# A change to a kernel

A Trainium2 kernel in raw Bass. Each change is traced through the code before it is run; then its result is given, and at the end why.

## The inputs

From the reference program:

~~~python
kernel_name = 'mk_vit_tower_cls_d2_tok_img1024_r4_8c9fb9'
~~~

The reference program's inputs, by name, type and shape:

~~~text
x: float32 [64, 3, 96, 96]
cls_tok: float32 [1, 1, 256]
L0_tok_W: float32 [256, 768]
L0_tok_b: float32 [256]
L0_tok_cls_token: float32 [1, 1, 256]
L0_tok_pos_embedding: float32 [1, 37, 256]
L0_attn_Wq: float32 [256, 256]
L0_attn_Wk: float32 [256, 256]
L0_attn_Wv: float32 [256, 256]
L0_attn_Wo: float32 [256, 256]
L0_ffn_Wr: float32 [256, 8]
L0_ffn_br: float32 [8]
L0_ffn_W1: float32 [8, 256, 1024]
L0_ffn_b1: float32 [8, 1024]
L0_ffn_W2: float32 [8, 1024, 256]
L0_ffn_b2: float32 [8, 256]
L1_attn_Wq: float32 [256, 256]
L1_attn_Wk: float32 [256, 256]
L1_attn_Wv: float32 [256, 256]
L1_attn_Wgamma: float32 [256, 16]
L1_attn_Wf: float32 [256, 16]
L1_attn_Wg1: float32 [256, 16]
L1_attn_Wg2: float32 [16, 256]
L1_attn_Wo: float32 [256, 256]
L1_attn_norm_w: float32 [256]
L1_ffn_W1: float32 [1024, 256]
L1_ffn_b1: float32 [1024]
L1_ffn_W2: float32 [256, 1024]
L1_ffn_b2: float32 [256]
~~~

## The kernel

This version passes the check below. Parts that the changes do not touch are left out, as marked.

~~~python
from contextlib import ExitStack, contextmanager
from itertools import count
import numpy as np
import concourse.bass as bass
from concourse import mybir
F32 = mybir.dt.float32
F32R = mybir.dt.float32r
BF16 = mybir.dt.bfloat16
ALU = mybir.AluOpType
ACT = mybir.ActivationFunctionType
AX = mybir.AxisListType
P = 128
IMAGES = 64
# ... lines 14 to 27 left out
CHUNKS = 8
CB = IMAGES // CHUNKS
CT = CB * SEQ
CP = CB * PATCHES
IP = CB // 2
# ... lines 33 to 60 left out
def layer_norm_turn(nc, bank, RES, STD, MV, XN, XH, XL, ident, name, loads=(), splits=(),
                    prepare=None, pool_first=None, pool_work=None):
# ... lines 63 to 150 left out
        self.nc, self.bank, self.ident = nc, bank, ident
# ... lines 152 to 215 left out
def add_product_and_stats(nc, bank, RES, BN, MV, OH, OL, wh, wl, name, pool_work=None):
# ... lines 217 to 254 left out
        psum = whole.enter_context(nc.psum_tensor("bank", [P, 8, 512], F32))
        bank = [psum[:, i, :] for i in range(8)]
# ... lines 257 to 278 left out
def front_stage(nc, sb, bank, ins, RES, BN, MV, STD, XN, XH, XL, ident, identb, hmask, att):
    def tiles(c):
        return [t for t in range(TILES) if c * CT < (t + 1) * P <= (c + 1) * CT]
    with ExitStack() as ctx:
# ... lines 283 to 296 left out
        with stage(nc, *pieces, *rings, "table_in", "ident_in", "small_in", "att_in", "table_ready", "cls_ready",
# ... lines 298 to 330 left out
            def _(pe):
                def project(c, m):
                    if c >= 1:
                        pe.wait_ge(added, HALVES * (c - 1) + m + 1)
                    for k in range(KP):
                        if m == 0:
                            if c == 0:
                                pe.wait_ge(w_lo, k + 1)
                            pe.wait_ge(x_lo, KP * c + k + 1)
                        ms = slice(m * P, (m + 1) * P)
                        for n, (left, right) in enumerate(split_products(
                                wh[:, k, ms], wl[:, k, ms], XHI[c % 2][:, k, :], XLO[c % 2][:, k, :])):
                            mm = nc.tensor.matmul(bank[m][:, 0:CP], left, right,
                                                  start=(k == 0 and n == 0), stop=(k == KP - 1 and n == 2))
                    mm.then_inc(product, 1)
# ... lines 346 to 364 left out
                for c in range(CHUNKS + 2):
                    if c < CHUNKS:
                        project(c, 0)
                    for t in tiles(c - 1):
                        turn_tokens(c - 1, t)
                    if c < CHUNKS:
                        project(c, 1)
# ... lines 372 to 421 left out
            def _(dve):
# ... lines 423 to 428 left out
                def add_table(c, m):
                    dve.wait_ge(product, HALVES * c + m + 1)
                    tokens = ET[:, m, c * CT:(c + 1) * CT].rearrange("p (b s) -> p b s", b=CB)
                    nc.vector.tensor_tensor(tokens[:, :, 2:SEQ], bank[m][:, 0:CP].rearrange("p (b s) -> p b s", b=CB),
                                            spread(table[:, m, 2:SEQ], 1, CB), ALU.add).then_inc(added, 1)
# ... lines 434 to 500 left out
def attention_buffers(sb, ctx):
    b = dict(wh=sb(ctx, "att_wh", [P, 5, HALVES, D], F32R), wl=sb(ctx, "att_wl", [P, 5, HALVES, D], F32R),
             cos=sb(ctx, "cos", [P, SEQ]), sin=sb(ctx, "sin", [P, SEQ]), causal=sb(ctx, "causal", [P, SEQ], BF16),
             emask=sb(ctx, "in_pair", [P, 2]),
             SH=[sb(ctx, f"chunk_hi{i}", [P, HALVES, CB, PAD], F32R) for i in range(2)],
             SL=[sb(ctx, f"chunk_lo{i}", [P, HALVES, CB, PAD], F32R) for i in range(2)],
             QT=[sb(ctx, f"q_t{i}", [P, HALVES, CB, PAD]) for i in range(2)])
    b["zeroed"] = [t[:].bitcast(F32) for t in b["SH"] + b["SL"]] + [t[:] for t in b["QT"]]
    return b
def softmax_attention(nc, sb, psum, bank, xh_c, xl_c, ident, identb, b):
    with ExitStack() as ctx:
        b["RC"] = sb(ctx, "rope_cos", [P, 2, CB, SEQ])
        b["RS"] = sb(ctx, "rope_sin", [P, 2, CB, SEQ])
        b["KT"] = sb(ctx, "k_t", [P, HALVES, CB, SEQ])
        b["PR"] = sb(ctx, "probs", [P, 2, HEADS, PAD])
        b["VB"] = [sb(ctx, f"v_pairs{i}", [P, CB, PAIRS, 2 * HD]) for i in range(2)]
# ... lines 517 to 520 left out
        b["KX"] = [sb(ctx, f"k_in_pair{i}", [P, HALVES, CB, 2, SEQ]) for i in range(2)]
        attention_pipeline(nc, psum, bank, xh_c, xl_c, ident, identb, b["emask"], b)
def attention_pipeline(nc, psum, bank, xh_c, xl_c, ident, identb, emask, b):
# ... lines 524 to 535 left out
    with stage(nc, "in_hi", "in_lo", "proj", "roped_c", "roped_s", "roped", "k_wide_0", "k_wide_1",
               "v_proj", "v_out", "scores", "maxed", "shifted", "exped", "summed", "inverted",
               "normed", "p_turned", "p_out", "out_t", "out_hi", "out_lo", "zeroed") as (
            block, in_hi, in_lo, proj, roped_c, roped_s, roped, k_wide_0, k_wide_1,
            v_proj, v_out, scores, maxed, shifted, exped, summed, inverted,
            normed, p_turned, p_out, out_t, out_hi, out_lo, zeroed):
        @block.tensor
        def _(pe):
            def project(k, n):
                if n >= 2:
                    pe.wait_ge(roped_c if n % 2 == 0 else roped_s, IP * k + n // 2)
                elif k >= 1:
                    pe.wait_ge(v_out, 4 * (IP * k - 1 + n))
                tensor, m = jobs[n]
                passes = [x for h in range(HALVES) for x in split_products(
                    wh[:, tensor, h, m * P:(m + 1) * P], wl[:, tensor, h, m * P:(m + 1) * P],
                    xh_c[:, h, k, :], xl_c[:, h, k, :])]
                for i, (left, right) in enumerate(passes):
                    mm = nc.tensor.matmul(bank[6 + n % 2][:, 0:CT], left, right,
                                          start=(i == 0), stop=(i == len(passes) - 1))
                mm.then_inc(proj, 1)
            def values(k, p):
# ... lines 558 to 562 left out
                else:
                    pe.wait_ge(v_out, 4 * (IP * k + p - 1))
# ... lines 565 to 604 left out
            def attend(n):
                c, p = n // IP, n % IP
                if p == 0:
                    pe.wait_ge(v_out, 4 * IP * (c + 1))
# ... lines 609 to 617 left out
            def dense(k, d):
                if k >= CHUNKS:
                    return
                if d < JOBS:
                    project(k, d)
# ... lines 623 to 637 left out
        def _(dve):
            def low_in(k):
                if k >= 2:
                    dve.wait_ge(v_proj, IP * (k - 1))
                for m in range(HALVES):
                    nc.vector.tensor_copy(SL[k % 2][:, m, :, 0:SEQ], xl_c[:, m, k, :].bitcast(F32).rearrange(
                        "p (b s) -> p b s", b=CB)).then_inc(in_lo, 1)
            def rope(k, d):
# ... lines 646 to 652 left out
                nc.vector.tensor_tensor(part[:, r % 2], bank[6 + d % 2][:, 0:CT].rearrange("p (b s) -> p b s", b=CB),
                                        spread(angle[:, :], 1, CB), ALU.mult).then_inc(done, 1)
# ... lines 655 to 699 left out
        def _(act):
            def high_in(k):
                if k >= 2:
                    act.wait_ge(v_proj, IP * (k - 1))
                for m in range(HALVES):
                    nc.scalar.activation(SH[k % 2][:, m, :, 0:SEQ], xh_c[:, m, k, :].bitcast(F32).rearrange(
                        "p (b s) -> p b s", b=CB), ACT.Copy).then_inc(in_hi, 1)
# ... lines 707 to 724 left out
            def values_out(k, d):
# ... lines 726 to 731 left out
                for s in range(2):
                    v4 = bank[6 + p % 2][half(s), 0:D].rearrange("p (g e d) -> p g e d", e=2, d=HD)
                    for e in range(2):
                        nc.scalar.activation(VB[k % 2][half(e), 2 * p + s, :, e * HD:(e + 1) * HD],
                                             v4[:, :, e, :], ACT.Copy).then_inc(v_out, 1)
# ... lines 737 to 1134 left out
        after = sb(ctx, "after", [P, P], F32R)
# ... lines 1136 to 1205 left out
def output_tail(nc, bank, ins, RES, BN, MV, STD, XN, XH, XL, ident, identr, G1, wg2s, woh, wol,
# ... lines 1207 to 1213 left out
    with stage(nc, "f_loaded", "eps_set", "ones_set", "abs_sum", "f_sum", "scale", "cut", "is_up", "is_down", "tern",
# ... lines 1215 to 1249 left out
        def _(pe):
# ... lines 1251 to 1282 left out
            def project(t):
                pe.wait_ge(lo_1, t + 1)
                if t < 2:
                    pe.wait_ge(y_ready, LEAD + t)
                else:
                    pe.wait_ge(summed, t - 1)
                passes = [x for k in range(HALVES) for x in split_products(
                    XH[:, k, cols(t)], XL[:, k, cols(t)], woh[:, k, :], wol[:, k, :])]
                for n, (left, right) in enumerate(passes):
                    mm = nc.tensor.matmul(bank[6 + t % 2][:, 0:D], left, right,
                                          start=(n == 0), stop=(n == len(passes) - 1))
                mm.then_inc(product, 1)
# ... lines 1295 to 1367 left out
            for j in range(TILES + 3):
# ... lines 1369 to 1371 left out
                if 0 <= j - 1 < TILES:
                    project(j - 1)
# ... lines 1374 to 1547 left out
                measured(t)
            magnitude(0)
            measured(7)
            measured(8)
            gated_stats(LEAD - 1)
            gated_aggregate(LEAD - 2)
            gated_aggregate(LEAD - 1)
            inverses(0)
            for i in range(2):
                whole_out(i, 0)
                whole_out(i, 1)
            magnitude(1)
            for j in range(TILES + 5):
                if 0 <= j - 1 < TILES:
                    low_gated(j - 1)
                if j == 2:
                    for i in range(2):
                        low_out(i, 0)
                        low_out(i, 1)
                if j == 3:
                    scales()
                if 0 <= j - 3 < TILES:
                    inverse(j - 3)
                gated(j + LEAD)
                if 0 <= j - 4 < TILES:
                    low_sum(j - 4)
                if 0 <= j - 2 < TILES:
                    add(j - 2)
                gated_stats(j + LEAD)
                if 0 <= j - 2 < TILES:
                    sum_stats(j - 2)
                gated_aggregate(j + LEAD)
                if 0 <= j - 2 < TILES:
                    sum_aggregate(j - 2)
                if j in (6, 11):
                    inverses(1 if j == 6 else 2)
        @block.gpsimd
        def _(pool):
            pool.wait_ge(cut, 2)
            for i in range(2):
                for q in range(PARTS):
                    n, qs = i * PARTS + q, slice(q * D, (q + 1) * D)
                    if i:
                        pool.wait_ge(ternary, n - PARTS + 1)
                    nc.gpsimd.tensor_scalar(up[:, qs], flat[i][:, qs], S[:, 2, i:i + 1], None, ALU.is_gt).then_inc(ups, 1)
                    nc.gpsimd.tensor_scalar(down[:, qs], flat[i][:, qs], S[:, 3, i:i + 1], None,
                                            ALU.is_lt).then_inc(downs, 1)
# ... lines 1595 to 1601 stand in the diff
DECAYS = 4
KINDS = D + 2 * HEADS
T_BATCHES = (range(0, 8), range(8, 16), range(16, HALF))
def solve_buffers(sb, ctx):
    return {
        "PA1": sb(ctx, "qk_and_ak1", [P, IP, HEADS, 2, SEQ], side="right"),
        "VH1": sb(ctx, "values1", [P, IP, HEADS, HD], side="right"),
        "GZ": sb(ctx, "step_scale", [P, 3, IP, HEADS], side="right"),
        "RX": sb(ctx, "u1_then_rest", [P, LANES, HD], side="right"),
        "OW": sb(ctx, "out_whole", [P, 2, 2, HALVES, 2, SEQ], side="right"),
        "TS": sb(ctx, "inverse_t", [P, LANES * HALF + TAIL], side="right"),
    }
def delta_buffers(sb, ctx, XN, late):
    spare = XN[:].rearrange("p t d -> p (t d)")
    products = 2 * (HALF - 1) * (HALF - 1)
    return {
        **late,
        "PA": [sb(ctx, "qk_and_ak0", [P, IP, HEADS, 2, SEQ]), late["PA1"]],
        "VH": [sb(ctx, "values0", [P, IP, HEADS, HD]), late["VH1"], sb(ctx, "values2", [P, IP, HEADS, HD])],
        "QK": [sb(ctx, f"q_and_k{i}", [P, HALVES, CB, 2, SEQ]) for i in range(2)],
        "SH": sb(ctx, "dchunk_hi", [P, HALVES, CB, PAD], F32R),
        "SL": sb(ctx, "dchunk_lo", [P, HALVES, CB, PAD], F32R),
        "KQ": sb(ctx, "k_square_then_norm", [P, HALVES, CT]),
        "SQ": sb(ctx, "sig_qk", [P, 2, CT]),
        "KX": sb(ctx, "dk_in_pair", [P, HALVES, CB, 2, PAD]),
        "SV": sb(ctx, "sig_v", [P, IP, KINDS]),
        "LF": sb(ctx, "log_f_parts", [P, 2, IP, HEADS], F32R),
        "PD": spare[:, 0:products].rearrange("p (h c s) -> p h c s", h=2, c=HALF - 1),
        "LZ": spare[:, products:products + 4 * LANES].rearrange("p (n i g) -> p n i g", n=4, i=IP),
        "MS": sb(ctx, "decay_steps", [P, 2, 2, HPH, SEQ], F32R),
        "DS": sb(ctx, "decay", [P, DECAYS, HPH, SEQ]),
        "AS": sb(ctx, "a_rows", [P, 2, HALF, HALF]),
        "TT": sb(ctx, "inverse", [P, 2, HB, HALF]),
    }
def delta_layer(nc, psum, bank, buffers, stages):
    Q, K, O = range(3)
    (PA, VH, SH, SL, KQ, SQ, KX, SV, GZ, LF, RX, PD, LZ, MS, DS, AS, TT, OW, TS) = (buffers[n] for n in (
        "PA", "VH", "SH", "SL", "KQ", "SQ", "KX", "SV", "GZ", "LF", "RX", "PD", "LZ", "MS", "DS", "AS", "TT", "OW", "TS"))
    (wh, wl, wvfh, wvfl, same, after, here, free_row, emask, ident, XH, XL, xh_c, xl_c) = (buffers[n] for n in (
        "wh", "wl", "wvfh", "wvfl", "same", "after", "here", "free_row", "emask", "ident", "XH", "XL", "xh_c", "xl_c"))
    wgh, wgl, G1, wg2, wg2s = (buffers[n] for n in ("wgh", "wgl", "G1", "wg2", "wg2s"))
    NK = KQ
    spans = [slice(t, min(t + 512, TOKENS)) for t in range(0, TOKENS, 512)]
    jobs = ((K, 0), (K, 1), (Q, 0), (Q, 1))
    def lane_rows(z):
        return PA[z % 2].rearrange("p i g x t -> p (i g) x t")
    def lane_values(y):
# ... lines 1649 to 1658 left out
    def images(t):
        return t.rearrange("p (b s) -> p b s", b=CB)
# ... lines 1661 to 1670 left out
    with stage(nc, "dproj", "sig", "silu", "k_sq", "k_n2", "k_max", "k_log", "k_inv",
               "k_unit", "in_pair", "dv_proj", "dv_sig", "dv_out", "z_parts", "z_act", "lf_whole", "lf_hi", "lf_lo",
               "scale_ready", "steps_ready", "d_log", "d_exp",
               "dscores", "pa_ready", "a_in", "scale_in", "a_taken", "t_mult", "t_solved", "t_out", "t_back",
               "u1_done", "u1_back", "r_done", "r_scaled", "rx_ready", "u2_done", "u2_back", "in_hi",
               "in_lo", "do_done", "do_odd", "do_whole", "do_hi", "do_lo",
               "g1", "g1_out", "g1_again", "g1_lo", "wg2_hi", "wg2_lo", "masks", "zeroed") as (
            block, proj, sig, silu, k_sq, k_n2, k_max, k_log, k_inv,
            k_unit, in_pair, v_proj, v_sig, v_out, z_parts, z_act, lf_whole, lf_hi, lf_lo,
            scale_ready, steps_ready, d_log, d_exp,
            dscores, pa_ready, a_in, scale_in, a_taken, t_mult, t_solved, t_out, t_back,
            u1_done, u1_back, r_done, r_scaled, rx_ready, u2_done, u2_back, in_hi,
            in_lo, o_done, o_odd, o_whole, o_hi, o_lo,
            g1_ready, g1_out, g1_again, g1_lo, wg2_hi, wg2_lo, masks, zeroed):
        @block.tensor
        def _(pe):
            def part(c, nxt, z, y):
                first = nxt == 0
                def project(n):
                    if nxt is None:
                        return
                    if n == 0 and nxt >= 1:
                        pe.wait_ge(k_max, HALVES * nxt)
                    if n == 0 and z:
                        pe.wait_ge(t_back, 3 * z)
                    if n >= 2:
                        pe.wait_ge(silu, 4 * nxt + n - 1)
                    tensor, m = jobs[n]
                    passes = [x for k in range(HALVES) for x in split_products(
                        wh[:, tensor, k, m * P:(m + 1) * P], wl[:, tensor, k, m * P:(m + 1) * P],
                        xh_c[:, k, nxt, :], xl_c[:, k, nxt, :])]
                    for i, (left, right) in enumerate(passes):
                        mm = nc.tensor.matmul(bank[6 + n % 2][:, 0:CT], left, right,
                                              start=(i == 0), stop=(i == len(passes) - 1))
                    mm.then_inc(proj, 1)
                def key_norm(m):
                    if nxt is None:
                        return
                    pe.wait_ge(k_sq, HALVES * nxt + m + 1)
                    pe.wait_ge(silu, 4 * nxt + m + 3)
                    nc.tensor.matmul(bank[6 + m][:, 0:CT], same[:, :], KQ[:, m, :],
                                     start=True, stop=True).then_inc(k_n2, 1)
                def values(p):
                    if c is None:
                        return
                    if p == 0:
                        pe.wait_ge(in_hi, HALVES * (c + 1))
                        pe.wait_ge(in_lo, HALVES * (c + 1))
                        if c == 0:
# ... lines 1720 to 1725 stand in the diff
                        mm = nc.tensor.matmul(bank[VALUE_BANKS[p]][:, 0:KINDS], left, right,
                                              start=(i == 0), stop=(i == len(passes) - 1))
                    mm.then_inc(v_proj, 1)
                def decay(b):
                    if c is None:
                        return
                    pe.wait_ge(steps_ready, CB * c + b + 1)
# ... lines 1733 to 1739 stand in the diff
                                              start=(part == 0), stop=(part == 1))
                    mm.then_inc(d_log, 1)
                def score(p):
                    if c is None:
# ... lines 1744 to 1750 stand in the diff
                            pe.wait_ge(a_taken, z + 1)
                    else:
                        pe.wait_ge(pa_ready, 2 * CB * c + 4 * p)
                    for m in range(HALVES):
                        for e in range(2):
                            ts = slice((2 * m + e) * 2 * SEQ, (2 * m + e + 1) * 2 * SEQ)
                            for s in range(2):
                                for g in range(PPH):
                                    rows = slice(g * QUAD, (g + 1) * QUAD)
                                    mm = nc.tensor.matmul(psum[half(s), g, ts], KX[rows, m, 2 * p + s, e, :],
                                                          buffers["QK"][c % 2][rows, m, 2 * p + s].rearrange("p x t -> p (x t)"),
                                                          start=True, stop=True)
                    mm.then_inc(dscores, 1)
                def low_part(i):
                    if not first:
                        return
                    passes = [x for k in range(HALVES) for x in split_products(
                        wgh[:, k, :], wgl[:, k, :], XH[:, k, spans[i]], XL[:, k, spans[i]])]
                    for n, (left, right) in enumerate(passes):
                        mm = nc.tensor.matmul(bank[i][0:HD, 0:spans[i].stop - spans[i].start], left, right,
                                              start=(n == 0), stop=(n == len(passes) - 1))
                    mm.then_inc(g1_ready, 1)
                def a_rows():
                    if z is None:
                        return
                    pe.wait_ge(pa_ready, 2 * CB * (z + 1))
                    pe.wait_ge(scale_ready, z + 1)
                    for r in range(4):
                        nc.tensor.matmul(psum[half(r // 2), r % 2, 0:HALF],
                                         GZ[block_rows(r), z % 3].rearrange("p i g -> p (i g)"),
                                         ident[block_rows(r), r * HB:r * HB + HALF], start=True, stop=True)
                    for t in range(1, HALF):
                        for r in range(4):
                            s, h = r // 2, r % 2
                            mm = nc.tensor.matmul(psum[half(s), h, t * HALF:(t + 1) * HALF],
                                                  lane_rows(z)[block_rows(r), :, 1, HALF * h + t],
                                                  ident[block_rows(r), r * HB:r * HB + HALF], start=True, stop=True)
                    mm.then_inc(a_in, 1)
                def inverse_out(k):
                    if z is None:
                        return
                    pe.wait_ge(t_solved, (HALF - 1) * z + T_BATCHES[k][-1])
                    if k == 2:
                        pe.wait_ge(t_back, 3 * z + 1)
                    elif nxt is not None:
                        pe.wait_ge(k_max, HALVES * nxt + k + 1)
                    elif z >= 1:
# ... lines 1798 to 1802 left out
                                                  ident[half(s), half(s)], start=True, stop=True)
                    mm.then_inc(t_out, 1)
                def place(lane):
                    n = lane % (LANES // 2) * HD
                    return slice(n, n + HD)
                def first_half(j):
                    if y is None:
                        return
                    if j == 0:
                        pe.wait_ge(t_back, 3 * (y + 1))
                    if z is not None:
                        pe.wait_ge(a_taken, z + 1)
                    elif y >= 1:
                        pe.wait_ge(o_whole, 4 * y)
                    for lane in range(LANES)[lanes(j)]:
                        for s in range(2):
                            rows = block_rows(2 * s)
                            mm = nc.tensor.matmul(psum[PAD * s:PAD * s + HALF, j, place(lane)],
                                                  TS[rows, lane * HALF:(lane + 1) * HALF], lane_values(y)[rows, lane, :],
                                                  start=True, stop=True)
                    mm.then_inc(u1_done, 1)
                def remainder(j):
                    if y is None:
                        return
                    pe.wait_ge(u1_back, 2 * y + j + 1)
                    for lane in range(LANES)[lanes(j)]:
                        for s in range(2):
                            rows = block_rows(2 * s)
                            mm = nc.tensor.matmul(psum[PAD * s + HB:PAD * s + HB + HALF, j, place(lane)],
                                                  lane_rows(y)[rows, lane, 1, HALF:SEQ], RX[rows, lane, :],
                                                  start=True, stop=True)
                    mm.then_inc(r_done, 1)
                def second_half(j):
                    if y is None:
                        return
                    pe.wait_ge(rx_ready, 2 * y + j + 1)
                    for lane in range(LANES)[lanes(j)]:
                        for s in range(2):
                            rows = block_rows(2 * s + 1)
                            mm = nc.tensor.matmul(psum[PAD * s + HB:PAD * s + HB + HALF, j, place(lane)],
                                                  TS[rows, lane * HALF:(lane + 1) * HALF], RX[rows, lane, :],
                                                  start=True, stop=True)
                    mm.then_inc(u2_done, 1)
                def output(j):
                    if y is None:
                        return
                    pe.wait_ge(u2_back, 2 * y + j + 1)
# ... lines 1850 to 1856 stand in the diff
                                for g in range(PPH):
                                    lane = p * HEADS + m * HPH + 2 * g
                                    mm = nc.tensor.matmul(
# ... lines 1860 to 1872 stand in the diff
                remainder(0)
                project(2)
                low_part(3)
                remainder(1)
                project(3)
                low_part(4)
                second_half(0)
                decay(0)
                second_half(1)
                decay(1)
                output(0)
                output(1)
                key_norm(0)
                key_norm(1)
                decay(2)
                score(0)
                decay(3)
                inverse_out(0)
                score(1)
                decay(4)
                decay(5)
                score(2)
                decay(6)
                decay(7)
                score(3)
                inverse_out(1)
                inverse_out(2)
            for k in range(stages):
                part(*roles(k))
        @block.scalar
        def _(act):
            def part(c, nxt, z, y):
                first = nxt == 0
                def forget_parts(p):
                    if c is None:
                        return
                    if p == 0 and c >= 1:
                        act.wait_ge(lf_whole, c)
                        act.wait_ge(scale_ready, c)
                    act.wait_ge(v_proj, IP * c + p + 1)
                    v = bank[VALUE_BANKS[p]][:, D:D + HEADS]
                    nc.scalar.activation(LZ[:, 0, p], v, ACT.Relu, scale=-1.0).then_inc(z_parts, 1)
                    nc.scalar.activation(LZ[:, 1, p], v, ACT.Abs).then_inc(z_parts, 1)
                def forget_logs():
                    if c is None:
                        return
                    act.wait_ge(z_parts, 2 * IP * (c + 1))
# ... lines 1920 to 1922 left out
                def sigmoid_values(p):
                    if c is None:
                        return
                    nc.scalar.activation(SV[:, p, :], bank[VALUE_BANKS[p]][:, 0:KINDS], ACT.Sigmoid).then_inc(v_sig, 1)
                def sigmoid(n):
                    if nxt is None:
                        return
                    act.wait_ge(proj, 4 * nxt + n + 1)
                    if 4 * nxt + n >= 2:
                        act.wait_ge(silu, 4 * nxt + n - 1)
                    nc.scalar.activation(SQ[:, n % 2], bank[6 + n % 2][:, 0:CT], ACT.Sigmoid).then_inc(sig, 1)
# ... lines 1934 to 1942 left out
                def decay(b):
                    if c is None:
                        return
                    act.wait_ge(d_log, CB * c + b + 1)
                    if CB * c + b >= DECAYS:
                        act.wait_ge(pa_ready, 2 * (CB * c + b - DECAYS + 1))
# ... lines 1949 to 1957 left out
                def inverse_back(k):
                    if z is None:
                        return
                    n = len(T_BATCHES[k])
                    act.wait_ge(t_out, 3 * z + k + 1)
                    nc.scalar.activation(
                        TS[:, 0:LANES * HALF].rearrange("p (l t) -> p t l", t=HALF)[:, T_BATCHES[k][0]:T_BATCHES[k][-1] + 1],
                        bank[6 + k % 2][:, 0:n * LANES].rearrange("p (t l) -> p t l", t=n), ACT.Copy).then_inc(t_back, 1)
                def first_back(j):
                    if y is None:
                        return
                    act.wait_ge(u1_done, 2 * y + j + 1)
                    nc.scalar.activation(RX[:, lanes(j), :], bank[j][:, :].rearrange("p (l d) -> p l d", d=HD),
                                         ACT.Copy).then_inc(u1_back, 1)
                def solution(j):
                    if y is None:
                        return
                    act.wait_ge(u2_done, 2 * y + j + 1)
                    nc.scalar.activation(solved(y)[:, j * LANES // 4:(j + 1) * LANES // 4, :],
                                         bank[j][:, :].rearrange("p (l d) -> p l d", d=2 * HD), ACT.Copy).then_inc(u2_back, 1)
                def padded(m):
                    if nxt is None:
                        return
                    if c is not None:
                        act.wait_ge(v_proj, IP * (c + 1))
                    if first:
                        act.wait_ge(zeroed, 4)
                    nc.scalar.activation(by_half(SH[:, m])[:, :, :, 0:HALF],
                                         by_half(images(xh_c[:, m, nxt, :].bitcast(F32))), ACT.Copy).then_inc(in_hi, 1)
                    nc.scalar.activation(by_half(SL[:, m])[:, :, :, 0:HALF],
                                         by_half(images(xl_c[:, m, nxt, :].bitcast(F32))), ACT.Copy).then_inc(in_lo, 1)
                def odd_out(j, s):
                    if y is None:
                        return
                    act.wait_ge(o_done, 2 * y + j + 1)
                    if j == 0 and s == 0 and y >= 1:
                        act.wait_ge(o_lo, 4 * y)
                    nc.scalar.activation(OW[:, j, s], own_and_other(j, s)[:, :, :, 1], ACT.Copy,
                                         scale=emask[:, 1:2]).then_inc(o_odd, 1)
                def high_out(j, s):
                    if y is None:
                        return
                    act.wait_ge(o_whole, 4 * y + 2 * j + s + 1)
                    nc.scalar.activation(out_view(xh_c, y, j, s), OW[:, j, s], ACT.Copy).then_inc(o_hi, 1)
                nc.scalar.preload_act_table_set("natural_log_exp_and_others")
                for p in range(IP):
# ... lines 2004 to 2017 stand in the diff
                sigmoid(3)
                for i in range(len(spans)):
                    low_high(i)
                nc.scalar.preload_act_table_set("natural_log_exp_and_others")
                solution(0)
                decay(0)
                solution(1)
                decay(1)
                for j in range(2):
                    odd_out(j, 0)
                    odd_out(j, 1)
                for j in range(2):
                    high_out(j, 0)
                    high_out(j, 1)
                inverse_norms()
                decay(2)
                decay(3)
                inverse_back(0)
                for b in range(4, CB):
                    decay(b)
                inverse_back(1)
                inverse_back(2)
            for k in range(stages):
                part(*roles(k))
        @block.vector
        def _(dve):
            def part(c, nxt, z, y):
                first = nxt == 0
                def a_out():
                    if z is None:
                        return
                    dve.wait_ge(a_in, z + 1)
                    if z == 0:
                        dve.wait_ge(zeroed, 8)
                    nc.vector.tensor_copy(AS[:, :, 0, :], psum[:, 0:2, 0:HALF]).then_inc(scale_in, 1)
                    dve.wait_ge(scale_in, z + 1)
                    nc.vector.tensor_tensor(AS[:, :, 1:HALF, :],
                                            psum[:, 0:2, HALF:HALF * HALF].rearrange("p h (t s) -> p h t s", s=HALF),
                                            spread(AS[:, :, 0, 1:HALF], 3, HALF), ALU.mult).then_inc(a_taken, 1)
                def inverse_row(t):
                    if z is None:
                        return
                    if t == 1:
                        dve.wait_ge(a_taken, z + 1)
                    else:
                        dve.wait_ge(t_solved, (HALF - 1) * z + t - 1)
# ... lines 2064 to 2067 left out
                def log_forget():
                    if c is None:
                        return
                    dve.wait_ge(z_act, 2 * (c + 1))
                    nc.vector.scalar_tensor_tensor(out=LZ[:, 3], in0=LZ[:, 0], scalar=-1.0, in1=LZ[:, 1],
                                                   op0=ALU.mult, op1=ALU.subtract).then_inc(lf_whole, 1)
                    dve.wait_ge(lf_whole, c + 1)
                    nc.vector.tensor_copy(LF[:, 0], LZ[:, 3]).then_inc(lf_hi, 1)
                    dve.wait_ge(lf_hi, c + 1)
                    nc.vector.tensor_tensor(LF[:, 1], LZ[:, 3], LF[:, 0].bitcast(F32), ALU.subtract).then_inc(lf_lo, 1)
# ... lines 2078 to 2092 left out
                def values_of(p):
                    if c is None:
                        return
                    dve.wait_ge(v_sig, IP * c + p + 1)
                    nc.vector.tensor_tensor(VH[c % 3][:, p].rearrange("p g d -> p (g d)"),
                                            bank[VALUE_BANKS[p]][:, 0:D], SV[:, p, 0:D], ALU.mult).then_inc(v_out, 1)
# ... lines 2099 to 2109 left out
                def weigh(b):
# ... lines 2111 to 2113 left out
                    dve.wait_ge(d_exp, CB * c + b + 1)
# ... lines 2115 to 2117 left out
                    for e in range(2):
                        n = 2 * m + e
                        nc.vector.tensor_tensor(
# ... lines 2121 to 2123 left out
                            ALU.mult).then_inc(pa_ready, 1)
# ... lines 2125 to 2128 left out
                    scale = GZ[:, y % 3].rearrange("p i g -> p (i g)")
                    nc.vector.tensor_tensor(RX[:, lanes(j), :], bank[j][:, :].rearrange("p (l d) -> p l d", d=HD),
                                            spread(scale[:, lanes(j)], 2, HD), ALU.mult).then_inc(r_scaled, 1)
                    dve.wait_ge(r_scaled, 2 * y + j + 1)
                    nc.vector.tensor_tensor(RX[:, lanes(j), :], RX[:, lanes(j), :], lane_values(y)[:, lanes(j), :],
                                            ALU.add).then_inc(rx_ready, 1)
                def whole_out(j, s):
                    if y is None:
                        return
                    dve.wait_ge(o_odd, 4 * y + 2 * j + s + 1)
                    nc.vector.scalar_tensor_tensor(
                        out=OW[:, j, s], in0=own_and_other(j, s)[:, :, :, 0], scalar=emask[:, 0:1], in1=OW[:, j, s],
                        op0=ALU.mult, op1=ALU.add).then_inc(o_whole, 1)
                def low_out(j, s):
                    if y is None:
                        return
                    dve.wait_ge(o_hi, 4 * y + 2 * j + s + 1)
                    nc.vector.tensor_tensor(out_view(xl_c, y, j, s), OW[:, j, s], out_view(xh_c, y, j, s).bitcast(F32),
                                            ALU.subtract).then_inc(o_lo, 1)
                def gate_parts():
                    if not first:
                        return
                    dve.wait_ge(wg2_hi, 1)
                    nc.vector.tensor_tensor(wg2s[GATE_PARTS[1], :], wg2[:, :],
                                            wg2s[GATE_PARTS[0], :].bitcast(F32), ALU.subtract).then_inc(wg2_lo, 1)
                    for i, ts in enumerate(spans):
                        dve.wait_ge(g1_out, i + 1)
                        nc.vector.tensor_tensor(G1[GATE_PARTS[2], ts], bank[i][0:HD, 0:ts.stop - ts.start],
                                                G1[GATE_PARTS[0], ts].bitcast(F32), ALU.subtract).then_inc(g1_lo, 1)
                def decay_masks():
                    if not first:
                        return
                    nc.vector.tensor_scalar(free_row[:, 2:3], free_row[:, 0:1], -1.0, None, ALU.mult).then_inc(masks, 1)
                    nc.vector.tensor_scalar(free_row[:, 3:4], free_row[:, 0:1], PAST, 1.0, ALU.mult,
                                            ALU.add).then_inc(masks, 1)
                    dve.wait_ge(zeroed, 1)
                    for s in range(2):
                        nc.vector.tensor_scalar(
                            after[half(s), half(s)].rearrange("p (h s) -> p h s", h=2)[:, :, 0:HALF],
                            here[half(s), :].rearrange("p (h s) -> p h s", h=2), -1.0, 1.0,
                            ALU.mult, ALU.add).then_inc(masks, 1)
                    dve.wait_ge(masks, 1)
                    for s in range(2):
                        nc.vector.tensor_scalar(
                            after[half(s), half(1 - s)].rearrange("p (h s) -> p h s", h=2)[:, :, 0:HALF],
                            here[half(s), :].rearrange("p (h s) -> p h s", h=2), 1.0, free_row[half(s), 2:3],
                            ALU.subtract, ALU.mult).then_inc(masks, 1)
# ... lines 2176 to 2193 stand in the diff
                with_values(1)
                silu_of(3)
                gate_parts()
                step_scale()
                for t in range(13, 17):
                    inverse_row(t)
                for j in range(2):
                    whole_out(j, 0)
                    whole_out(j, 1)
                bounded(0)
                bounded(1)
                for j in range(2):
                    low_out(j, 0)
                    low_out(j, 1)
                weigh(0)
                weigh(1)
                inverse_row(17)
                weigh(2)
                weigh(3)
                inverse_row(18)
                weigh(4)
                weigh(5)
                unit_key(0)
                unit_key(1)
                weigh(6)
                weigh(7)
            for k in range(stages):
                part(*roles(k))
        @block.gpsimd
        def _(pool):
            def part(c, nxt, z, y):
                first = nxt == 0
                def keys_in_pair(m, e):
                    if c is None:
                        return
                    if m == 0 and e == 0:
                        pool.wait_ge(k_unit, HALVES * (c + 1))
                        if c >= 1:
                            pool.wait_ge(dscores, IP * c)
                    nc.gpsimd.tensor_tensor(
                        by_half(KX[:, m, :, e, :])[:, :, :, 0:HALF], by_half(buffers["QK"][c % 2][:, m, :, 1, :]),
                        spread(spread(spread(emask[:, e], 1, CB), 2, 2), 3, HALF), ALU.mult).then_inc(in_pair, 1)
                def steps(b):
                    if c is None:
                        return
                    if b == 0:
                        pool.wait_ge(lf_lo, c + 1)
                    if b == 0 and c == 0:
                        pool.wait_ge(masks, 7)
                    if CB * c + b >= 2:
                        pool.wait_ge(d_log, CB * c + b - 1)
# ... lines 2245 to 2281 left out
                for b in range(2, CB):
# ... lines 2283 to 2442 left out
~~~

## The check

Each version is built for the chip and then run in the instruction-level simulator with its race detector on. The run must end, and the outputs must be finite and agree with the reference within bounds. A version can fail by a data race, a semaphore race, a deadlock, NaN or inf, wrong values, a read of memory that it has not written, or a refusal by the build. The simulator fills memory that was never written with NaN and refuses most reads of bytes that still belong to an earlier tile.

## Change 1, to the kernel above

~~~diff
--- before.py
+++ after.py
@@ -1595,7 +1595,7 @@
                     pool.wait_ge(ups, n + 1)
                     pool.wait_ge(downs, n + 1)
                     nc.gpsimd.tensor_tensor(tern[i][:, qs], up[:, qs], down[:, qs], ALU.subtract).then_inc(ternary, 1)
-VALUE_BANKS = (2, 3, 4, 5)
+VALUE_BANKS = (4, 5, 2, 3)
 HALF = SEQ // 2
 HB = 32
 LANES = IP * HEADS
@@ -1720,6 +1720,8 @@
                             pe.wait_ge(g1_lo, len(spans))
                         else:
                             pe.wait_ge(d_exp, CB * c)
+                    if p == 2 and c >= 1:
+                        pe.wait_ge(pa_ready, 2 * CB * c)
                     passes = [x for k in range(HALVES) for x in split_products(
                         pair(SH, p, k), pair(SL, p, k), wvfh[:, k, :], wvfl[:, k, :])]
                     for i, (left, right) in enumerate(passes):
@@ -1733,7 +1735,7 @@
                     if b >= 2:
                         pe.wait_ge(d_exp, CB * c + b - 1)
                     else:
-                        pe.wait_ge(v_out, IP * c + b + 3)
+                        pe.wait_ge(v_out, IP * c + b + 1)
                     for part in range(2):
                         mm = nc.tensor.matmul(bank[4 + b % 2][:, 0:CT], after[:, :],
                                               MS[:, b % 2, part].rearrange("p g t -> p (g t)"),
@@ -1744,7 +1746,7 @@
                         return
                     if p == 0:
                         pe.wait_ge(in_pair, 2 * HALVES * (c + 1))
-                        pe.wait_ge(v_out, IP * c + 2)
+                        pe.wait_ge(v_out, IP * c + 4)
                         if y is not None:
                             pe.wait_ge(o_whole, 4 * (y + 1))
                         elif z is not None:
@@ -1850,7 +1852,7 @@
                     if j == 0 and c is None and y >= 1:
                         pe.wait_ge(o_whole, 4 * y)
                     if j == 0 and c is not None:
-                        pe.wait_ge(v_out, IP * c + 2)
+                        pe.wait_ge(v_out, IP * c + 4)
                     for p in (2 * j, 2 * j + 1):
                         for m in range(HALVES):
                             for s in range(2):
@@ -1860,13 +1862,13 @@
                                         own_and_other(j, s)[32 * g:32 * g + 32, m, p % 2], solved(y)[half(s), lane // 2, :],
                                         lane_rows(y)[half(s), lane:lane + 2, 0, :], start=True, stop=True)
                     mm.then_inc(o_done, 1)
-                a_rows()
                 for p in range(IP):
                     values(p)
+                a_rows()
                 low_part(0)
                 low_part(1)
+                project(0)
                 first_half(0)
-                project(0)
                 first_half(1)
                 project(1)
                 low_part(2)
@@ -2004,14 +2006,12 @@
                     forget_parts(p)
                 forget_logs()
                 nc.scalar.preload_act_table_set("sigmoid_and_others")
-                sigmoid_values(0)
-                sigmoid_values(1)
+                for p in range(IP):
+                    sigmoid_values(p)
+                sigmoid(0)
                 first_back(0)
-                sigmoid(0)
-                sigmoid_values(2)
                 first_back(1)
                 sigmoid(1)
-                sigmoid_values(3)
                 padded(0)
                 sigmoid(2)
                 padded(1)
@@ -2176,18 +2176,18 @@
                     dve.wait_ge(masks, 6)
                     nc.vector.tensor_scalar(here[:, :], here[:, :], free_row[:, 3:4], None, ALU.mult).then_inc(masks, 1)
                 decay_masks()
+                log_forget()
+                values_of(0)
                 a_out()
-                for t in range(1, 9):
+                values_of(1)
+                for t in range(1, 5):
                     inverse_row(t)
-                log_forget()
+                values_of(2)
+                values_of(3)
                 silu_of(0)
-                values_of(0)
-                values_of(1)
-                for t in range(9, 12):
+                for t in range(5, 12):
                     inverse_row(t)
                 silu_of(1)
-                values_of(2)
-                values_of(3)
                 with_values(0)
                 silu_of(2)
                 inverse_row(12)
~~~

### Trace

1. The hunks in diff order.
 - `VALUE_BANKS` becomes (4, 5, 2, 3): values p=0,1 move to banks 4,5 and p=2,3 to banks 2,3.
 - `values(p)`: new wait `pa_ready >= 2 * CB * c` at p == 2, c >= 1.
 - PE `decay(b)`, b<2: `v_out` target 4c+b+3 becomes 4c+b+1 (banks 4,5).
 - `score(0)` and `output(0)`: `v_out` target 4c+2 becomes 4c+4 (banks 0-3).
 - PE order: values before `a_rows` (banks 0,1); `project(0)` (bank 6) before `first_half(0)` (bank 0).
 - ACT order: all four `sigmoid_values`, then `sigmoid(0)`, then `first_back(0)`.
 - DVE order: `log_forget` and `values_of(0)` before `a_out`; the other values, `silu_of(0)` and the inverse rows are interleaved anew.

2. Sizes. CB=8 and IP=4. `T_BATCHES` ends at HALF, and the inverse rows end at 18, so HALF=19, SEQ=38, CT=304. The role offsets fit the counts: nxt=k, c=k-1, z=k-2, y=k-3. `first_half` waits `t_back` 3(y+1) at its start, which is every batch up to z-1.

3. Banks 4,5 under values(0) and values(1). Could a previous decay still be being read there? Before `values(0)` stands `pe.wait_ge(d_exp, CB * c)`. At c=1 the target is 8, so all eight ACT reads of bank 4+b%2 for chunk 0 are done; at c=7 it is 56. At c=0 the wait is `g1_lo` 5, and `low_part` used banks 0 to 4, with both the ACT and DVE reads of each behind g1_lo. No visible op besides decay uses bank 5. Closed by the d_exp wait.

4. Banks 2,3 under values(2) and values(3). `score` writes psum[half(s), g], g over PPH banks. `PPH` is not printed, but QUAD rows of 128 give 4, hence banks 0-3. Their readers are the DVE `weigh` ops, eight of them with two `pa_ready` increments each. Formerly `a_rows` stood ahead with `pa_ready` 2*CB*(z+1). With z=c-1 that equals the new `2 * CB * c`: 16 at c=1, 112 at c=7. The target is the whole previous chunk. Output reads of banks 2,3 for the preceding y were finished before `score(0)` of that stage, through `o_whole` 4(y+1). At c=0, g1_lo covers low_part(2) and low_part(3). The new wait replaces exactly what the move gave up.

5. Do values(0) and values(1) lose anything else that the waits of `a_rows` gave? Those are pa_ready and `scale_ready` z+1. The values operands are SH/SL (in_hi, in_lo at 2(c+1)) and the weights, none tied to GZ or PA. Writing LZ and SV later on ACT is held by `lf_whole` c and `scale_ready` c in `forget_parts(0)`. Nothing is lost.

6. Decay over the value banks. decay(0) writes bank 4, holding values p=0. Readers: ACT `forget_parts(0)`, ACT `sigmoid_values(0)`, DVE `values_of(0)`. values_of(0) waits v_sig 4c+1; ACT is strict FIFO and that increment is attached to the later ACT read, while values_of(0) gives v_out 4c+1. So 4c+b+1 at b=0 covers all three. For b=1: bank 5, p=1, 4c+2. DVE issues values in order 0,1,2,3, so v_out 4c+2 cannot come from another p. decay(2) waits d_exp 8c+1, as before.

7. Output and score over banks 2,3. p=2 and p=3 are released by v_out 4c+3 and 4c+4, and both consumers wait for 4c+4. The definition of `own_and_other` is left out; each (j,s) spans HALVES*2*2*38=304 columns, one bank each. output(0) waits only u2_back 2y+1, while bank 1 may still be read by solution(1), so j=0 fits banks 2,3 and j=1 banks 0,1. Decay writes 4,5 before output, so those cannot be output's banks. With 4c+4 all value banks are free, so any placement is as safe on this count as it was. When y is None, score(0) alone carries the wait.

8. `a_rows` after values: it writes banks 0,1 behind pa_ready 16(z+1), unchanged. DVE `a_out` waits a_in z+1. ACT meanwhile reads banks 2-5 and DVE reads bank 4 or its own banks 0,1; no bank is shared by two engines here. The Trainium skill counts even two readers on one bank × quadrant as a collision. For p=0, values_of(0) follows sigmoid_values(0) through v_sig, and ACT then reads other banks.

9. `project(0)` before `first_half(0)`. Bank 6 was read by the norm chain (k_max 2*nxt) and by inverse_back(0) and (2); project itself waits `t_back` 3*z. At k=3, z=1, it is 3: all of z=0. At z=0 or None no inverse_out has run. `project(1)` has no wait, but it follows in PE order and the same two counts cover bank 7. Nothing relied on first_half's wait.

10. WAR on SBUF from earlier DVE work. `log_forget` writes LF, which the Pool steps of c-1 read. Chain: z_act from z_parts from v_proj, PE past d_exp 8c, from d_log 8c, from steps_ready 8c. Pool is done. `values_of(0)` writes VH[c%3], last used by y-1 in the previous stage: PE first_half there precedes v_proj 4c+1 in PE order, and DVE's own use was earlier in its queue with rx_ready consumed by second_half, ahead of v_proj. The first values_of no longer follows a_in, but the v_sig chain stands in its place. TT and AS keep a_out, behind a_in, ahead of inverse_row(1).

11. `silu_of(0)` comes after row 4 instead of row 8. Its body is left out; its input is sig 4nxt+1, from proj, issued after the previous stage's score on PE. So readers of QK[nxt%2] by score(c-1) are finished, and score had waited for Pool's in_pair. `sigmoid(0)` keeps silu 4nxt-1 for SQ[0]. first_back(0) writes RX after u1_done, behind last stage's second_half.

12. Is there a cycle? Middle stage k=4: nxt=4, c=3, z=2, y=1. PE values(0) needs only stage 3 results (d_exp 24), values(2) needs pa_ready 48 from stage 3. ACT gets v_proj 16, gives z_act; DVE log_forget proceeds. ACT sigmoid_values 0-3 run, DVE values_of(0), then a_out (a_in 3; PE needs only pa_ready 48 and scale_ready 3). PE project(0) needs k_max 8 and t_back 6, so ACT `sigmoid(0)` passes without this stage's a_out. first_half waits a_taken 3, given; then first_back, project(1), sigmoid(1). DVE silu_of(0) waits only sigmoid(0), and silu_of(1) waits sigmoid(1), whose supply needs a_taken only. remainder(0) needs u1_back; project(2) needs silu 17; project(3) needs silu 18, given before DVE's with_values(0). No back edge.

13. End stages. k=8: nxt None, c=7, z=6; project skips, values(2) waits 112. k=9: c None, z=7; a_rows waits 128. At k=0, c, z and y are None and only low_part and project run. DVE rows: 1-4, 5-11, 12, 13-16, 17, 18, all 18 in order, each waiting t_solved 18z+t-1. No count changed and no semaphore gained a second incrementer.

14. Weighing. The riskiest access is values(2)/(3) writing banks 2,3 ahead of a_rows, closed by `pe.wait_ge(pa_ready, 2 * CB * c)`; next is decay(0) on bank 4 at v_out 4c+1, closed by the v_sig wait inside values_of. The unseen bodies of `silu_of`, `inverse_row` and the Pool order leave a small doubt. No fault was found on the printed lines; the forecast is a pass.

Verdict before the run: it passes the check (chance of passing: 90 in 100).

### Result

The version passed the check. It also gave the right result on a Trainium2 chip.

## Why change 1 passed

A near version failed with a data race:

~~~text
PsumBankConflict: PSUM bank conflict (core 0): DVE READ(bank) and the earlier PE WRITE(bank) both use PSUM bank 2, partitions 0-31, and nothing orders them: the earlier instruction is PE instruction #8444 and engine DVE is only synchronized with PE instructions through #8443.
Prior Instruction I-15181 :  PE Matmult wait:S[d_exp]>=8 out=[dt.float32@bank_set+1024:[[4096, 128], [1, 288]]] in=[dt.float32r@delta_wvfh_75_set:[[576, 128], [1, 288]], dt.float32r@dchunk_hi_102_set:[[1024, 128], [1, 128]]] start_tensor_calc=True stop_tensor_calc=False tile_size=(128, 128) tile_position=(0, 0) 
[cut]
~~~

From that version to this one:

~~~diff
--- before.py
+++ after.py
@@ -1596,5 +1596,5 @@
                     pool.wait_ge(downs, n + 1)
                     nc.gpsimd.tensor_tensor(tern[i][:, qs], up[:, qs], down[:, qs], ALU.subtract).then_inc(ternary, 1)
-VALUE_BANKS = (2, 3, 4, 5)
+VALUE_BANKS = (4, 5, 2, 3)
 HALF = SEQ // 2
 HB = 32
@@ -1721,4 +1721,6 @@
                         else:
                             pe.wait_ge(d_exp, CB * c)
+                    if p == 2 and c >= 1:
+                        pe.wait_ge(pa_ready, 2 * CB * c)
                     passes = [x for k in range(HALVES) for x in split_products(
                         pair(SH, p, k), pair(SL, p, k), wvfh[:, k, :], wvfl[:, k, :])]
@@ -1734,5 +1736,5 @@
                         pe.wait_ge(d_exp, CB * c + b - 1)
                     else:
-                        pe.wait_ge(v_out, IP * c + b + 3)
+                        pe.wait_ge(v_out, IP * c + b + 1)
                     for part in range(2):
                         mm = nc.tensor.matmul(bank[4 + b % 2][:, 0:CT], after[:, :],
@@ -1745,5 +1747,5 @@
                     if p == 0:
                         pe.wait_ge(in_pair, 2 * HALVES * (c + 1))
-                        pe.wait_ge(v_out, IP * c + 2)
+                        pe.wait_ge(v_out, IP * c + 4)
                         if y is not None:
                             pe.wait_ge(o_whole, 4 * (y + 1))
@@ -1851,5 +1853,5 @@
                         pe.wait_ge(o_whole, 4 * y)
                     if j == 0 and c is not None:
-                        pe.wait_ge(v_out, IP * c + 2)
+                        pe.wait_ge(v_out, IP * c + 4)
                     for p in (2 * j, 2 * j + 1):
                         for m in range(HALVES):
~~~

The easiest place to break is PE `values(p)` writing banks 2 and 3 while DVE still weighs the previous chunk's scores. The change issues values ahead of `a_rows`, and `a_rows` carried `pe.wait_ge(pa_ready, 2 * CB * (z + 1))`. With z = c-1, that wait protected banks 2 and 3 in the passing kernel.

The near version has no such wait. Its `VALUE_BANKS = (2, 3, 4, 5)` lets `values(0)` write bank 2 behind `wait:S[d_exp]>=8`, the target for c = 1. `d_exp` comes from ACT's decay work, which itself waits `pa_ready` only up to 2 * (CB * c + b - DECAYS + 1): 8 of chunk 0's 16 increments at b = 7, and PE's own wait in `score(3)` reaches 12, so the DVE reads of the last four increments are not covered. The message names that write (`bank_set+1024`, 288 columns) and a DVE READ of bank 2. The reading instruction is not named; likely it is a `weigh` of chunk 0.

Here `VALUE_BANKS = (4, 5, 2, 3)` puts p = 0 and 1 on the decay banks, which `d_exp >= CB * c` does free. For p = 2, `pe.wait_ge(pa_ready, 2 * CB * c)` waits for 16 increments at c = 1, all of the previous chunk's weighing. p = 3 follows it in PE order.

The deciding rule is that two engines may not use one PSUM bank and quadrant unordered. It comes from the message and from the Trainium skill's PSUM page.

The trace in hindsight. The forecast was right. Step 4 decided it: `pa_ready` 2*CB*c is 16 at c = 1 and 112 at c = 7, equal to the old `a_rows` target. Step 3 supplies the other half, `d_exp` for banks 4 and 5.

Step 7 is false in "output(0) waits only u2_back 2y+1": it also waits `v_out` 4c+4 when c is not None, and `o_whole` 4y when c is None and y >= 1.

Step 13 is false in "each waiting t_solved 18z+t-1": row 1 waits `a_taken` z+1. It is also false in "only low_part and project run" at k=0: `key_norm` returns only when nxt is None, so it runs there too.

The four-bank score span in step 4, the role offsets in step 2, output's banks in step 7 and `silu_of` in step 11 rested on left-out lines. The simulator pass shows no race there for this version; the chip run separately gave the right result.

To carry over. When a PE block moves ahead of one whose wait also freed its PSUM banks, list the last readers of each bank it writes, and check that a wait now ahead of the write counts the engine that reads, or an engine that had itself waited for those reads, not only another engine's progress.
